# A change to a kernel

A Trainium2 kernel in raw Bass. Each change is traced through the code before it is run; then its result is given, and at the end why.

## The inputs

From the reference program:

~~~python
kernel_name = 'mk_prb_d2_jaxref_r8_669eb8'
~~~

The reference program's inputs, by name, type and shape:

~~~text
L0_attn_x: float32 [8, 256, 256]
L0_attn_Wqkv_w: float32 [288, 256]
L0_attn_Wqkv_b: float32 [288]
L0_attn_out_w: float32 [256, 256]
L0_attn_out_b: float32 [256]
L0_ffn_wq_gate: int32 [704, 256]
L0_ffn_s_gate: float32 [704]
L0_ffn_wq_up: int32 [704, 256]
L0_ffn_s_up: float32 [704]
L0_ffn_wq_down: int32 [256, 704]
L0_ffn_s_down: float32 [256]
L1_attn_wq_codes: float32 [256, 2048]
L1_attn_wq_scales: float32 [8, 2048]
L1_attn_bq: float32 [2048]
L1_attn_wk_codes: float32 [256, 2048]
L1_attn_wk_scales: float32 [8, 2048]
L1_attn_bk: float32 [2048]
L1_attn_wv_codes: float32 [256, 2048]
L1_attn_wv_scales: float32 [8, 2048]
L1_attn_bv: float32 [2048]
L1_attn_wo_codes: float32 [2048, 256]
L1_attn_wo_scales: float32 [64, 256]
L1_attn_bo: float32 [256]
L1_ffn_gate_w: float32 [16, 256]
L1_ffn_w1: float32 [16, 176, 256]
L1_ffn_w2: float32 [16, 256, 176]
L1_ffn_w3: float32 [16, 176, 256]
L1_ffn_sw1: float32 [352, 256]
L1_ffn_sw2: float32 [256, 352]
L1_ffn_sw3: float32 [352, 256]
~~~

## The kernel

This version passes the check below. Parts that the changes do not touch are left out, as marked.

~~~python
from contextlib import ExitStack
import numpy as np
import concourse.bass as bass
from concourse import mybir
F32 = mybir.dt.float32
R32 = mybir.dt.float32r
I32 = mybir.dt.int32
U32 = mybir.dt.uint32
ALU = mybir.AluOpType
ACT = mybir.ActivationFunctionType
AX = mybir.AxisListType
ds = bass.ds
P = 128
SEQS, SEQ, D = 8, 256, 256
TOKENS = SEQS * SEQ
DC = D // P
PAIR = 2 * SEQ
TURNS = TOKENS // PAIR
# ... lines 19 to 26 left out
FEAT = HEADS1 * HD1
BLOCK = 32
EXPERTS, INTER, SHARED = 16, 176, 352
ST = [min(m, SHARED - P) for m in range(0, SHARED, P)]
# ... lines 31 to 34 left out
    def __init__(self, sem, per_turn=0, head=0):
        self.sem, self.per_turn, self.head = sem, per_turn, head
    def at(self, turn, n):
        return turn * self.per_turn + (self.head + n)
def stage_layer0(nc, ctx, dram):
    QW = D + P + HD0
    V_AT = P - HD0
    DUP_H, DUP_S = 5 * P - HT[5], 2 * P - ST[2]
# ... lines 43 to 46 left out
    def sem(name):
        return ctx.enter_context(nc.semaphore(name))
    PC = 256
    CHUNKS = DC * FEAT // PC
# ... lines 51 to 56 left out
    w_s2 = [sb(f"w_s2{i}", [P, len(ST), D], R32) for i in range(2)]
    sT = [sb(f"sT{i}", [P, len(ST), PAIR], R32) for i in range(2)]
    qT = [t[:, 0:DC, :] for t in sT]
    xn1T = [sb(f"xn1T{i}", [P, DC, PAIR], R32) for i in range(2)]
    gated_s = sb("gated_s", [P, 2, PAIR])
# ... lines 62 to 81 left out
    k3 = sb("k3", [P, 2, SEQ], R32)
# ... lines 83 to 118 left out
    with ExitStack() as staging:
# ... lines 120 to 131 left out
        raw_s2 = stage("raw_s2", [P, len(ST), D])
# ... lines 133 to 220 left out
                act.activation(high, raw, ACT.Copy).then_inc(prep_act, 1)
        @block.vector
        def _(dve):
            dve.wait_ge(scales_in, 16)
            dve.tensor_scalar(block_scales[0:D // BLOCK, :], block_scales[0:D // BLOCK, :], HD1 ** -0.5, None, ALU.mult)\
                .then_inc(scaled, 1)
            dve.wait_ge(raw_in, FIRST)
            dve.tensor_scalar(w_gate[:], raw_int[:], ZERO_POINT, None, ALU.subtract).then_inc(prep_dve, 1)
            dve.wait_ge(raw_in, FIRST + 16)
            dve.tensor_scalar(w_up[:], raw_int[:], ZERO_POINT, None, ALU.subtract).then_inc(prep_dve, 1)
            dve.tensor_scalar(raw_qkv[:, :, 0:D], raw_qkv[:, :, 0:D], HD0 ** -0.5, None, ALU.mult).then_inc(prep_dve, 1)
            dve.wait_ge(columns_in, 16 * len(column_loads))
            dve.tensor_scalar(bq[:], bq[:], HD0 ** -0.5, None, ALU.mult).then_inc(prep_dve, 1)
            dve.wait_ge(const_ok, 7)
            dve.tensor_scalar(w_down[:], raw_down[:], ZERO_POINT, None, ALU.subtract).then_inc(prep_dve, 1)
            dve.tensor_scalar(half_gate[:], s_gate[:], 0.5, None, ALU.mult).then_inc(prep_dve, 1)
            dve.wait_ge(prep_dve, 6)
            dve.tensor_tensor(scale_h[:], half_gate[:], s_up[:], ALU.mult).then_inc(prep_dve, 1)
            for n, (raw, high, low) in enumerate(splits):
                dve.wait_ge(prep_act, 4 + n)
                dve.tensor_tensor(low, raw, high.bitcast(F32), ALU.subtract).then_inc(prep_dve, 1)
    assert nc.sbuf_base == region_stage
    nc.sbuf_base = region_top
    ps_m = [psum(f"ps_m{i}") for i in range(3)]
    ps_s = [psum(f"ps_s{i}") for i in range(2)]
    ps_t = psum("ps_t")
    ps_c = psum("ps_c")
    ps_b = psum("ps_b0")
    DC_HEADS = HEADS0 // DC
    def heads_of(j, nj):
        return [c * DC_HEADS + j + a for a in range(nj) for c in range(DC)]
    turn_units = []
    for s in range(2):
        turn_units += [(s, 0, j, 2) for j in range(0, DC_HEADS, 2)]
        turn_units += [(s, 1, j, 1) for j in range(DC_HEADS)]
    NU = len(turn_units)
    units = [(p, *u) for p in range(TURNS) for u in turn_units]
    ALL = len(units)
    group_end = [max(n for n, u in enumerate(turn_units) if u[:2] == (s, t)) for s in range(2) for t in range(2)]
    EARLY = 8
    NF = 2 * len(HT)
    front = [("xT", 0, 0), ("xT", 0, 1), ("q", 0, 0), ("q", 0, 1), ("kv", 0, 0), ("kv", 0, 1)] + [("ffn", 0, i) for i in range(EARLY)]
    SHARED_ITEMS = [("ffs", n) for n in range(2 * len(ST))] + [("close", 2 * len(ST))]
# ... lines 264 to 274 stand in the diff
        b = p * NU
        for n, i in zip(FFN_AT[p], range(EARLY if p == 0 else 0, NF + 1)):
            early[b + n].append(("ffn", p, i))
        if p:
            early[b + 3].append(("kv", p, 1))
# ... lines 280 to 286 stand in the diff
            ctx_at[b + n + 3] = ("ctx", p, i)
            ctx_high_at[b + n + 4] = (p, i)
            late[b + out].append(("out", p, i))
            xn1_at[b + normed] = (p, i)
            late[b + normed].append(("norm", p, i))
        for n, at in enumerate(BACK_AT[p]):
            back_at.setdefault(b + at, []).append((p, n))
    for g, item in ctx_at.items():
        early[g].append(item)
    for g in range(END):
        late[g].sort(key=lambda item: item[0] == "out")
    order = front + [i for a, b in zip(early, late) for i in a + b if i[0] != "ffn" or i[2] < NF]
    NI = len(order)
    number = {item: n for n, item in enumerate(order)}
# ... lines 301 to 307 stand in the diff
    def back_count(p, n):
        return BANKED * p + sum(kind != "close" for kind, _ in BACK[p][:n])
    def stats_of(i):
        return TP + i
    own = sem("dve_own")
    var_ok = sem("var_ok")
    half_ok = sem("half_ok")
    zero_ok = sem("zero_ok")
    cleared = sem("cleared")
    rstd_ok = sem("rstd_ok")
    ln_done = sem("ln_done")
# ... lines 319 to 325 stand in the diff
    p_ok = Signal(sem("p_ok"), head=2)
    t_full = Signal(sem("t_full"))
    t_high = Signal(sem("t_high"))
    t_low = Signal(sem("t_low"), head=1)
    pv_ok = Signal(sem("pv_ok"), head=2)
    rinv_ok = Signal(sem("rinv_ok"))
    wide_ok = Signal(sem("wide_ok"))
    ctx_high = Signal(sem("ctx_high"))
    ctx_low = Signal(sem("ctx_low"))
    norm1_ok = Signal(sem("norm1_ok"))
    h_high = Signal(sem("h_high"))
    h_low = Signal(sem("h_low"), head=2)
    b_full = Signal(sem("back_full"))
    b_act = Signal(sem("back_act"))
    b_done = Signal(sem("back_done"), head=1)
    hs_high = Signal(sem("hs_high"))
    hs_low = Signal(sem("hs_low"), head=2)
    x1_ok = Signal(sem("x1_ok"))
    xn1_out = Signal(sem("xn1_out"), 16)
    xT_out = Signal(sem("xT_out"), 32)
    x1_out = Signal(sem("x1_out"), 16)
    lg_out = Signal(sem("lg_out"), 16)
    w_in = [Signal(sem(f"w_in{i}"), 16 * 2) for i in range(2)]
    w_own = sem("w_own")
    w_done = sem("w_done")
    w_out = [Signal(sem(f"w_out{i}"), 32, 32) for i in range(2)]
    def sync(sp):
        def load_chunk(n):
            m, half, at = n // CHUNKS, n % CHUNKS // (CHUNKS // 2), n % (CHUNKS // 2) * PC
            sp.dma_start(codes[:, n % 2, :], dram["w_codes"][m, half, :, at:at + PC]).then_inc(w_in[n % 2].sem, 16)
            sp.dma_start(scales[:, n % 2, :], dram["scales"][m, half, :, at:at + PC].unsqueeze(1).to_broadcast([P // BLOCK, BLOCK, PC]))\
                .then_inc(w_in[n % 2].sem, 16)
        def chunk(n):
            m, half, h = n // CHUNKS, n % CHUNKS // (CHUNKS // 2), n % (CHUNKS // 2) * (PC // HD1)
            if n % 4 == 0:
                sp.dma_start(dram["xs"].rearrange("(u t p) n -> u p t n", u=4 * TURNS, p=P)[n // 4],
                             zeros[:].unsqueeze(1).to_broadcast([P, SLOT_TILES // (4 * TURNS), D])).then_inc(cleared, 16)
            sp.wait_ge(w_done, n + 1)
            for i in range(2):
                sp.dma_start(dram["w_head"][m, h:h + PC // HD1, :, i * D + half * HD1:i * D + (half + 1) * HD1].rearrange("h p n -> p h n"),
                             parts[i][:, n % 2, :].bitcast(F32).rearrange("p (h n) -> p h n", n=HD1)).then_inc(w_out[n % 2].sem, 16)
            if n + 2 < TURNS * CHUNKS:
# ... lines 368 to 382 stand in the diff
                sp.dma_start(q3[HD0 * r:HD0 * (r + 1), :, s * SEQ:(s + 1) * SEQ].bitcast(F32),
                             dram["q_scr"][i, :, s * SEQ:(s + 1) * SEQ].rearrange("(h d) t -> d h t", d=HD0)).then_inc(q3_got[s], 16)
        def store_normed(p):
            sp.wait_ge(item_done.sem, item_done.at(0, number["norm", p, TP - 1] + 1))
            sp.dma_start(dram["xn1"][p], xn1[:].rearrange("p t n -> p (t n)")).then_inc(xn1_out.sem, 16)
            for i in range(2):
                sp.dma_start(dram["xn1T"][2 * p + i], xn1T[i][:].bitcast(F32).rearrange("p c n -> p (c n)")).then_inc(xT_out.sem, 16)
        def store_sum(p):
            sp.wait_ge(b_done.sem, b_done.at(0, back_count(p, BACK[p].index(("sum", TP - 1)) + 1)))
            sp.dma_start(dram["x1"][p], x1[:].rearrange("p t n -> p (t n)")).then_inc(x1_out.sem, 16)
        def store_logits(p):
            sp.wait_ge(b_done.sem, b_done.at(0, back_count(p, BACK[p].index(("logit", 0)) + 1)))
            sp.dma_start(dram["logits"][p], lgT[:]).then_inc(lg_out.sem, 16)
        for i in range(2):
            sp.sem_inc(w_out[i].sem, 32)
        sp.wait_ge(zero_ok, 1)
# ... lines 399 to 425 stand in the diff
        for i in range(2):
            sp.wait_ge(w_out[i].sem, w_out[i].at(TURNS * CHUNKS // 2, 0))
        return store_normed, store_logits, store_sum
    def gpsimd(pool):
        pool.memset(zeros[:], 0.0).then_inc(zero_ok, 1)
        pool.memset(minus_half[:], -0.5).then_inc(half_ok, 1)
        pool.wait_ge(half_ok, 1)
        roots = [0]
        def inverse_root(at, k):
            roots[0] += 1
            pool.wait_ge(var_ok, roots[0])
            pool.tensor_tensor(rstd[:, at:at + k], var_eps[:, at:at + k], minus_half[:, at:at + k], ALU.pow).then_inc(rstd_ok, 1)
        def split(n):
            b = n % 2
            pool.wait_ge(w_in[b].sem, w_in[b].at(n // 2 + 1, 0))
            pool.wait_ge(w_out[b].sem, w_out[b].at(n // 2, 0))
            pool.tensor_tensor(parts[0][:, b, :], codes[:, b, :], scales[:, b, :], ALU.mult).then_inc(w_own, 1)
            pool.wait_ge(w_own, 2 * n + 1)
            pool.tensor_tensor(codes[:, b, :], codes[:, b, :], scales[:, b, :], ALU.mult).then_inc(w_own, 1)
            pool.wait_ge(w_own, 2 * n + 2)
            pool.tensor_tensor(parts[1][:, b, :], codes[:, b, :], parts[0][:, b, :].bitcast(F32), ALU.subtract).then_inc(w_done, 1)
# ... lines 447 to 461 stand in the diff
        lows(front)
        for g in range(END):
            p, n = divmod(g, NU)
            if g in ln_stats_at:
                inverse_root(ln_stats_at[g][1] * TP // 2, TP // 2)
            for kind, _, i in late[g - 1] if g else ():
# ... lines 468 to 479 stand in the diff
            p, s, t, j, nj = units[g]
            w = (t + 1) * P
            act.wait_ge(max_ok.sem, max_ok.at(0, g + 1))
            for a, h in enumerate(heads_of(j, nj)):
                last = act.activation(probs[:, g % 3, a * w:(a + 1) * w], ps_s[g % 2][:, a * w:(a + 1) * w], ACT.Exp,
                                      bias=neg_max[:, g % 2, a:a + 1], scale=1.0,
                                      accum_out=sums[:, 2 * s + t, h:h + 1])
            last.then_inc(p_ok.sem, 1)
        def high_probs(g):
            act.wait_ge(t_full.sem, t_full.at(0, g + 1))
            act.wait_ge(pv_ok.sem, pv_ok.at(0, g - 1))
            act.activation(pT[0][:, g % 2, :], ps_t[:], ACT.Copy).then_inc(t_high.sem, 1)
        def high_of(item, dst, src, bias=None):
            act.wait_ge(item_full.sem, item_full.at(0, number[item] + 1))
            if bias is None:
                act.activation(dst, src, ACT.Copy).then_inc(item_act.sem, 1)
            else:
                act.activation(dst, src, ACT.Identity, bias=bias).then_inc(item_act.sem, 1)
        def shared(p, n):
            kind, i = BACK[p][n]
            at = back_count(p, n)
            if (kind == "ffs" and i % 2 == 0 and i) or kind == "close":
# ... lines 502 to 508 stand in the diff
                act.wait_ge(b_full.sem, b_full.at(0, at + 1))
                act.wait_ge(hs_low.sem, hs_low.at(0, len(ST) * p + m - 1))
                act.activation(gated_s[:, m % 2, :], ps_b[:], ACT.Tanh, scale=0.5).then_inc(b_act.sem, 1)
        def ffn_parts(item):
            _, p, i = item
            m = i // 2
            if i % 2 == 0 and m:
                act.wait_ge(item_done.sem, item_done.at(0, number["ffn", p, i - 1] + 1))
                if m == 1 and p:
                    act.wait_ge(item_full.sem, item_full.at(0, number["out", p - 1, TP - 1] + 1))
                act.activation(hT[0][:, m - 1, :], gated[:, (m - 1) % 2, :], ACT.Copy).then_inc(h_high.sem, 1)
            if i % 2 == 0 and i < NF:
                act.wait_ge(item_full.sem, item_full.at(0, number[item] + 1))
                act.wait_ge(h_low.sem, h_low.at(0, len(HT) * p + m - 1))
                act.activation(gated[:, m % 2, :], bank(item)[:], ACT.Tanh, scale=half_gate[:, m:m + 1]).then_inc(item_act.sem, 1)
        def early_item(item):
            kind, p, i = item
            if kind == "xT":
                high_of(item, xnT[0][:, i, :], bank(item)[:])
            if kind == "q":
                high_of(item, qT[0][:, i, :], bank(item)[:], bq[:, i:i + 1])
            if kind == "kv":
                high_of(item, k3[0:48, i, :], bank(item)[0:48, 0:SEQ], bk[:])
            if kind == "ffn":
                ffn_parts(item)
            if kind == "ctx":
                high_of(item, rinv_t[:], bank(item)[:, 0:D])
        for item in front:
            early_item(item)
        def step(g):
            if 2 <= g < ALL + 2:
                high_probs(g - 2)
            if g < ALL:
                exps(g)
            if g in ctx_high_at:
                p, i = ctx_high_at[g]
                act.wait_ge(item_done.sem, item_done.at(0, number["ctx", p, i] + 1))
                act.activation(cT[0][:, i, :, :].rearrange("p c n -> p (c n)"), ctx_f[:], ACT.Copy).then_inc(ctx_high.sem, 1)
            for item in early[g]:
                early_item(item)
            for at in back_at.get(g, ()):
                shared(*at)
            if g in sums_at:
                p, i = sums_at[g]
                act.wait_ge(rinv_ok.sem, rinv_ok.at(0, TP * p + i + 1))
                act.activation(rinv_wide[:].rearrange("p (h d) -> p h d", h=HEADS0),
                               rinv[:].unsqueeze(2).to_broadcast([P, HEADS0, HD0]), ACT.Copy).then_inc(wide_ok.sem, 1)
            for item in late[g]:
                kind, p, i = item
                if kind == "norm":
                    if i == 0:
                        act.wait_ge(xT_out.sem, xT_out.at(p, 0))
                    high_of(item, xn1T[0][:, :, i * P:(i + 1) * P], bank(item)[:, 0:D].rearrange("p (c n) -> p c n", c=DC))
        for g in range(ALL):
            step(g)
        return step
    def vector(dve):
# ... lines 566 to 571 stand in the diff
            ins.then_inc(own, 1)
        def settle():
            dve.wait_ge(own, linked[0])
        def link(ins):
            count(ins)
            settle()
        def statistics(at, xs):
            for t, x in enumerate(xs):
                count(dve.bn_stats(stats[:, at + t, :], x))
            settle()
            for t in range(len(xs)):
                count(dve.bn_aggr(mv[:, at + t, :], stats[:, at + t, :]))
            settle()
            dve.tensor_scalar(var_eps[:, at:at + len(xs)], mv[:, at:at + len(xs), 1], EPS, None, ALU.add).then_inc(var_ok, 1)
        roots = [0]
        def normalise(at, xs, outs, done):
            roots[0] += 1
            dve.wait_ge(rstd_ok, roots[0])
            for t, (x, out) in enumerate(zip(xs, outs)):
                dve.tensor_scalar(out, x, mv[:, at + t, 0:1], rstd[:, at + t:at + t + 1], ALU.subtract, ALU.mult).then_inc(done, 1)
        def tiles_of(t):
            return [t[:, i, :] for i in range(TP)]
        def low_of(item, dst, src, high, bias=None):
            dve.wait_ge(item_act.sem, item_act.at(0, act_number[item] + 1))
            if bias is None:
                dve.tensor_tensor(dst, src, high.bitcast(F32), ALU.subtract).then_inc(item_done.sem, 1)
            else:
                dve.scalar_tensor_tensor(out=dst, in0=src, scalar=bias, in1=high.bitcast(F32), op0=ALU.add,
                                         op1=ALU.subtract).then_inc(item_done.sem, 1)
        def ffn_tile(item):
            _, p, i = item
            m = i // 2
            if i == NF:
                return
            if i % 2 == 0:
                dve.wait_ge(item_act.sem, item_act.at(0, act_number[item] + 1))
                dve.scalar_tensor_tensor(out=gated[:, m % 2, :], in0=gated[:, m % 2, :], scalar=1.0, in1=bank(item)[:],
                                         op0=ALU.add, op1=ALU.mult).then_inc(item_done.sem, 1)
            else:
                dve.wait_ge(item_full.sem, item_full.at(0, number[item] + 1))
                dve.wait_ge(item_done.sem, item_done.at(0, number[item]))
                dve.scalar_tensor_tensor(out=gated[:, m % 2, :], in0=bank(item)[:], scalar=scale_h[:, m:m + 1], in1=gated[:, m % 2, :],
                                         op0=ALU.mult, op1=ALU.mult).then_inc(item_done.sem, 1)
# ... lines 615 to 620 stand in the diff
                dve.scalar_tensor_tensor(out=gated_s[:, m % 2, :], in0=gated_s[:, m % 2, :], scalar=1.0, in1=ps_b[:],
                                         op0=ALU.add, op1=ALU.mult).then_inc(b_done.sem, 1)
            if kind == "ffs" and i % 2 == 1:
                m = i // 2
                dve.wait_ge(b_full.sem, b_full.at(0, at + 1))
                dve.wait_ge(b_done.sem, b_done.at(0, at))
                dve.scalar_tensor_tensor(out=gated_s[:, m % 2, :], in0=ps_b[:], scalar=0.5, in1=gated_s[:, m % 2, :],
                                         op0=ALU.mult, op1=ALU.mult).then_inc(b_done.sem, 1)
            if kind == "logit":
                dve.wait_ge(b_full.sem, b_full.at(0, at + 1))
                dve.wait_ge(lg_out.sem, lg_out.at(p, 0))
                dve.tensor_copy(lgT[:], ps_b[0:2 * EXPERTS, :]).then_inc(b_done.sem, 1)
            if kind == "sum":
                dve.wait_ge(b_full.sem, b_full.at(0, at + 1))
                dve.tensor_tensor(x1[:, i, :], x1[:, i, :], ps_b[:, 0:D], ALU.add).then_inc(b_done.sem, 1)
        def keys_values(item):
            s, out = item[2], bank(item)
            dve.wait_ge(item_act.sem, item_act.at(0, act_number[item] + 1))
            dve.scalar_tensor_tensor(out=k3[32:48, s, :], in0=out[32:48, 0:SEQ], scalar=bk[32:48, :],
                                     in1=k3[32:48, s, :].bitcast(F32), op0=ALU.add, op1=ALU.subtract)
            by_part = out[:, SEQ:SEQ + 4 * HD0].rearrange("p (t i d) -> p i t d", t=2, i=2)
            link(dve.tensor_tensor(vf[:, s], by_part[:, 0], bv[:], ALU.add))
            link(dve.tensor_tensor(vf[:, s], vf[:, s], by_part[:, 1], ALU.add))
            v_high, v_low = (v_wide[:, i * TP * P:(i + 1) * TP * P].rearrange("p (t n) -> p t n", n=P)[:, 2 * s:2 * s + 2, V_AT:]
                             for i in range(2))
            link(dve.tensor_copy(v_high, vf[:, s]))
            dve.tensor_tensor(v_low, vf[:, s], v_high.bitcast(F32), ALU.subtract).then_inc(item_done.sem, 1)
        def early_item(item):
            kind, p, i = item
            if kind == "xT":
                low_of(item, xnT[1][:, i, :], bank(item)[:], xnT[0][:, i, :])
            if kind == "q":
                low_of(item, qT[1][:, i, :], bank(item)[:], qT[0][:, i, :], bq[:, i:i + 1])
            if kind == "kv":
                keys_values(item)
            if kind == "ffn":
                ffn_tile(item)
        def context(item):
            _, p, i = item
            dve.wait_ge(pv_ok.sem, pv_ok.at(0, p * NU + group_end[i] + 1))
            dve.wait_ge(item_act.sem, item_act.at(0, act_number[item] + 1))
            dve.tensor_tensor(ctx_f[:], ps_c[:, 0:D], rinv_t[:], ALU.mult).then_inc(item_done.sem, 1)
        def residual(item):
            _, p, i = item
            dve.wait_ge(item_full.sem, item_full.at(0, number[item] + 1))
            link(dve.tensor_tensor(both_f[:], bank(item)[:, D:2 * D], s_down[:], ALU.mult))
            dve.tensor_tensor(both_f[:], bank(item)[:, 0:D], both_f[:], ALU.add).then_inc(item_done.sem, 1)
        def residual_sum(item):
            _, p, i = item
            dve.wait_ge(item_done.sem, item_done.at(0, number[item] + 1))
# ... lines 671 to 678 left out
        for item in front:
            early_item(item)
        def step(g):
# ... lines 682 to 686 left out
            if 2 <= g < ALL + 2:
                dve.wait_ge(t_high.sem, t_high.at(0, g - 1))
                dve.tensor_tensor(pT[1][:, g % 2, :], ps_t[:], pT[0][:, g % 2, :].bitcast(F32), ALU.subtract)\
# ... lines 690 to 693 left out
            if g in sums_at:
                p, i = sums_at[g]
                dve.wait_ge(p_ok.sem, p_ok.at(0, p * NU + group_end[i] + 1))
                dve.reciprocal(rinv[:], sums[:, i, :]).then_inc(rinv_ok.sem, 1)
            if g in ctx_high_at:
                p, i = ctx_high_at[g]
                dve.wait_ge(ctx_high.sem, ctx_high.at(0, TP * p + i + 1))
                dve.tensor_tensor(cT[1][:, i, :, :].rearrange("p c n -> p (c n)"), ctx_f[:],
                                  cT[0][:, i, :, :].rearrange("p c n -> p (c n)").bitcast(F32), ALU.subtract).then_inc(ctx_low.sem, 1)
# ... lines 703 to 713 left out
            for at in back_at.get(g, ()):
# ... lines 715 to 731 left out
    def tensor(pe):
        pe.sem_inc(pv_ok.sem, 2)
# ... lines 734 to 737 left out
        def shared(p, n):
            kind, i = BACK[p][n]
            if kind == "close":
                return
            if n == 0:
                pe.wait_ge(item_done.sem, item_done.at(0, number["norm", p, TP - 1] + 1))
            if BACK[p][n] == ("sum", 0):
                pe.wait_ge(hs_low.sem, hs_low.at(0, len(ST) * (p + 1)))
            pe.wait_ge(b_done.sem, b_done.at(0, back_count(p, n)))
            if kind == "ffs":
                at = (i % 2) * SHARED + ST[i // 2]
# ... lines 749 to 755 left out
            else:
                for m in range(len(ST)):
                    last = product3(ps_b[:, 0:D], [x[:, m, i * P:(i + 1) * P] for x in sT], [w[:, m, :] for w in w_s2],
                                    m == 0, m == len(ST) - 1)
            last.then_inc(b_full.sem, 1)
        def begin(item):
            if number[item] >= LAST:
                pe.wait_ge(item_done.sem, item_done.at(0, number[item]))
            else:
                pe.wait_ge(item_done.sem, item_done.at(0, number[item] + 1 - len(ps_m)))
# ... lines 766 to 768 left out
        def scores(g):
# ... lines 770 to 773 left out
            if t == 0 and j == 0:
                pe.wait_ge(item_done.sem, item_done.at(0, number["kv", p, s] + 1))
# ... lines 776 to 789 left out
        def context(g):
            p, s, t, j, nj = units[g]
            pe.wait_ge(t_low.sem, t_low.at(0, g + 1))
            if j == 0 and (p or s or t):
                before = ("ctx", p, 2 * s + t - 1) if s or t else ("ctx", p - 1, TP - 1)
                pe.wait_ge(item_done.sem, item_done.at(0, number[before] + 1))
# ... lines 796 to 806 left out
        def item_work(item):
            kind, p, i = item
            if item == ("q", p, 0):
                pe.wait_ge(item_done.sem, item_done.at(0, number["xT", p, DC - 1] + 1))
# ... lines 811 to 819 left out
            if kind == "xT":
# ... lines 821 to 828 left out
            if kind == "kv":
                for c in range(DC):
                    product3(out[:, 0:SEQ], [w[:, c, D:D + P] for w in w_qkv],
                             [x[:, c, i * SEQ:(i + 1) * SEQ] for x in xnT], c == 0, False)
                for t in range(2):
                    for c in range(DC):
                        for a in range(2):
                            last = pe.matmul(out[:, SEQ + t * 2 * HD0:SEQ + (t + 1) * 2 * HD0],
# ... lines 837 to 861 left out
        for item in front:
            item_work(item)
        def step(g):
# ... lines 865 to 868 left out
            for item in early[g]:
                if item[0] != "ffn" or item[2] < NF:
                    item_work(item)
            for at in back_at.get(g, ()):
                shared(*at)
            if 3 <= g < ALL + 3:
                context(g - 3)
            for item in late[g]:
                item_work(item)
        for g in range(ALL):
            step(g)
        return step
    return dict(sync=sync, gpsimd=gpsimd, scalar=scalar, vector=vector, tensor=tensor, steps=ALL, flushed=END,
                banks=(ps_m, ps_s, ps_t, ps_c, ps_b), ident=ident, columns=columns, neg_max=neg_max_a, sums=sums_a,
                regions=(region_back, region_main, region_heads, region_top),
                items=(item_done.sem, item_done.at(0, LAST), item_done.at(0, LAST + 1), item_done.at(0, NI)),
                exps=(p_ok.sem, p_ok.at(0, ALL)), halves=(t_low.sem, t_low.at(0, ALL)),
                back=(b_done.sem, b_done.at(0, BANKED * TURNS)),
                logits_out=(lg_out.sem, lg_out.at(TURNS, 0)), sums_out=(x1_out.sem, x1_out.at(TURNS, 0)),
                normed_out=(xn1_out.sem, xn1_out.at(TURNS, 0)), turned_out=(xT_out.sem, xT_out.at(TURNS, 0)))
W_HEAD = 2 * D
HALF = INTER // 2
TOP_K = 2
SLOT_TILES = -(-(TOP_K * TOKENS + EXPERTS * (P - 1)) // P)
SLOT_TILES += SLOT_TILES % 2
SLOTS = SLOT_TILES * P
def stage_second(nc, ctx, dram, layer):
    H = HEADS1
    G = TURNS * H
    FIRST_EXPERT = 16
    FIRST_ROUTE = 3
    LAST_ROUTE = FIRST_ROUTE + 8
    RANK_STEP = FIRST_ROUTE + 3
    RING = 4
    UP = DC * 2 * INTER
    DOWN = 2 * D
    V_PIECES = ((0, 2), (2, 6), (6, 10), (10, H))
    O_PIECES = ((0, 4), (4, 8), (8, 12), (12, H))
    def phase(n):
        kind = "XDHU"[n % 4]
        j = (n - {"X": 0, "U": 3, "H": 6, "D": 9}[kind]) // 4
        return (kind, j) if 0 <= j < SLOT_TILES else (None, 0)
# ... lines 911 to 918 stand in the diff
    def sb(name, shape, dt=F32):
        return nc.alloc_sbuf_tensor(name, shape, dt)
    def sem(name):
        return ctx.enter_context(nc.semaphore(name))
    region_back, region_main, region_heads, region_top = layer["regions"]
    ident, columns, neg_max, sums = layer["ident"], layer["columns"], layer["neg_max"], layer["sums"]
    nc.sbuf_base = region_main
    w_qk = [sb(f"w_qk{a}", [P, 2, W_HEAD], R32) for a in range(2)]
    xT = [[sb(f"xTa0_{i}", [P, DC, PAIR], R32) for i in range(2)]]
    w_v = [sb(f"w_v{i}", [P, DC, FEAT], R32) for i in range(2)]
    assert nc.sbuf_base == region_heads
    qT = [sb(f"qTa{i}", [P, PAIR], R32) for i in range(2)]
    kT = [sb(f"kTa{i}", [P, PAIR], R32) for i in range(2)]
    v = [sb(f"v{i}", [P, TP, 2 * HD1], R32) for i in range(2)]
    probs = sb("probs_a", [P, 2, 2, SEQ])
    pT = [sb(f"pTa{i}", [P, 2, 512], R32) for i in range(2)]
    oT = [sb(f"oT{i}", [P, PAIR], R32) for i in range(2)]
    xT.append([sb(f"xTa1_{i}", [P, DC, PAIR], R32) for i in range(2)])
    w_out = [sb(f"w_out{i}", [P, 2, H // 2 * D], R32) for i in range(2)]
    rows = sb("rows_s", [P, TILES, D])
    ex = [rows[:, k * RING:(k + 1) * RING, :] for k in range(TOP_K)]
    region_sums = nc.sbuf_base
    xe = sb("xe", [P, TILES, D])
    nc.sbuf_base = region_sums
    lgT = sb("lgT_r", [2 * EXPERTS, TOKENS])
    nc.sbuf_base = region_back
    bo = sb("bo_wide", [P, D])
    slots = [sb(f"slot{k}", [P, TILES], I32) for k in range(TOP_K)]
    weight = [sb(f"weight{k}", [P, TILES]) for k in range(TOP_K)]
    expert = sb("expert", [1, SLOT_TILES], I32)
    region_experts = nc.sbuf_base
    lg_high = sb("lg_high", [P, TILES, EXPERTS])
    lg = sb("lg_r", [P, TILES, EXPERTS])
    work = [sb(f"work{i}", [P, TILES, EXPERTS]) for i in range(2)]
    chance = sb("probs_r", [P, TILES, EXPERTS])
    masks = [sb(f"mask{i}", [P, TILES, EXPERTS]) for i in range(TOP_K)]
    chosen = sb("chosen", [P, TILES, EXPERTS], R32)
    rank = sb("rank", [P, TILES, EXPERTS])
    totals = [sb(f"totals{i}", [P, TILES, EXPERTS]) for i in range(2)]
    row = sb("row_r", [P, TILES])
    falling = sb("falling", [P, EXPERTS])
    place = sb("place", [P, TILES])
    counts_i = sb("counts_i", [P, EXPERTS], I32)
# ... lines 962 to 969 left out
    before = sb("before", [P, P], R32)
    all_f = sb("all_f", [P, P])
    ones = sb("ones_r2", [P, P], R32)
    assert nc.sbuf_base <= region_main
# ... lines 974 to 985 left out
    assert nc.sbuf_base <= region_main
    (bank_q, bank_k, bank_y), ps_s, ps_t0, ps_t1, ps_y0 = layer["banks"]
# ... lines 988 to 1020 left out
    def _(sp):
        store_normed, store_logits, store_sum = layer["sync"](sp)
        def load_head(g):
            sp.dma_start(w_qk[g % 2][:].bitcast(F32), dram["w_head"][0:2, g % H].rearrange("m p n -> p m n")).then_inc(w_got[g % 2], 16)
        def load_x(u):
            for i in range(2):
                sp.dma_start(xT[u % 2][i][:].bitcast(F32).rearrange("p c n -> p (c n)"), dram["xn1T"][2 * u + i]).then_inc(x_got[u % 2], 16)
# ... lines 1028 to 1065 left out
        for g in range(G):
# ... lines 1067 to 1069 left out
            if g == 0:
                store_normed(TURNS - 1)
                sp.wait_ge(layer["items"][0], layer["items"][3])
                resident(w_out, 3, *O_PIECES[0], o_got[0])
                resident(w_v, 2, *V_PIECES[1], v_got[1])
            if g == 1:
                store_logits(TURNS - 1)
                sp.wait_ge(*layer["logits_out"])
# ... lines 1078 to 1088 left out
            if g == 6:
                sp.wait_ge(*layer["normed_out"])
                sp.wait_ge(*layer["turned_out"])
                sp.dma_start(rows[:].rearrange("p (u t) n -> p u (t n)", u=TURNS), dram["xn1"].rearrange("u p n -> p u n")).then_inc(rows_got, 16)
            if g == 7:
                sp.wait_ge(*layer["sums_out"])
# ... lines 1095 to 1119 left out
    def _(pool):
        layer["gpsimd"](pool)
        pool.wait_ge(*layer["back"])
# ... lines 1123 to 1140 left out
        for j in range(SLOT_TILES):
            b = j % 2
            pool.wait_ge(up_high, j + 1)
            pool.tensor_tensor(we_up[1][:, b, :], raw_up[:, b, :], we_up[0][:, b, :].bitcast(F32), ALU.subtract).then_inc(up_ok, 1)
# ... lines 1145 to 1149 left out
            pool.tensor_tensor(we_down[1][:, b, :], raw_down[:, b, :], we_down[0][:, b, :].bitcast(F32), ALU.subtract)\
# ... lines 1151 to 1177 left out
    def _(act):
        l0_step = layer["scalar"](act)
        l0_step(layer["steps"])
# ... lines 1181 to 1209 left out
        for g in range(G + 1):
            now, back, odd, h = g < G, g >= 1, g % 2, g % H
            E = FIRST_EXPERT <= g < G
            if now:
                act.wait_ge(q_full, g + 1)
                act.activation(qT[0][:], bank_q[:], ACT.Identity, bias=columns[:, 0, h:h + 1]).then_inc(q_high, 1)
# ... lines 1216 to 1235 left out
            if now:
                for s in range(2):
                    act.wait_ge(max_ok, 2 * g + s + 1)
                    for t in range(2):
                        last = act.activation(probs[:, s, t, :], ps_s[s][:, t * SEQ:(t + 1) * SEQ], ACT.Exp,
# ... lines 1241 to 1266 left out
    def _(dve):
        l0_step = layer["vector"](dve)
        dve.wait_ge(cols_got, 16)
        dve.tensor_scalar(columns[:, 0, :], columns[:, 0, :], HD1 ** -0.5, None, ALU.mult).then_inc(cols_ok, 1)
        def low(dst, src, high, bias, signal):
            dve.scalar_tensor_tensor(out=dst, in0=src, scalar=bias, in1=high.bitcast(F32), op0=ALU.add,
                                     op1=ALU.subtract).then_inc(signal, 1)
        def after_slot(n):
            kind, j = phase(n)
            if kind == "X":
                dve.wait_ge(ex_high, j + 1)
                dve.tensor_tensor(xeT[1][:], slot_bank(n)[:, 0:D], xeT[0][:].bitcast(F32), ALU.subtract).then_inc(ex_low, 1)
# ... lines 1279 to 1285 left out
            if kind == "H":
                dve.wait_ge(h_high, j + 1)
                dve.tensor_tensor(hT[1][:], slot_bank(n)[0:HALF, 0:2 * P], hT[0][:].bitcast(F32), ALU.subtract).then_inc(h_low, 1)
        def take_v(g):
            a = g % 2
            dve.wait_ge(v_high, g + 1)
            dve.tensor_tensor(v[1][:, 2 * a:2 * a + 2, :].rearrange("p t n -> p (t n)"), (bank_k, bank_q)[a][:],
                              v[0][:, 2 * a:2 * a + 2, :].rearrange("p t n -> p (t n)").bitcast(F32), ALU.subtract)\
                .then_inc(v_done, 1)
        steps = [0]
        def link(ins):
            steps[0] += 1
            ins.then_inc(own, 1)
            dve.wait_ge(own, steps[0])
# ... lines 1300 to 1329 left out
        def routing(part):
            if part == 0:
# ... lines 1332 to 1334 left out
                dve.tensor_tensor(work[0][:], lg[:], wide(row[:]), ALU.subtract).then_inc(shifted, 1)
# ... lines 1336 to 1351 left out
            if part == 7:
# ... lines 1353 to 1356 left out
                link(dve.tensor_tensor(flat(rank), flat(rank), flat(totals[0]), ALU.subtract))
# ... lines 1358 to 1374 left out
            if part == 13:
                link(dve.tensor_tensor(first[:], ends[1][:], tiles_f[:], ALU.subtract))
# ... lines 1377 to 1387 left out
        l0_step(layer["steps"])
        for g in range(G + 2):
            now, back, odd, h = g < G, 1 <= g <= G, g % 2, g % H
            E = FIRST_EXPERT <= g < G
            if now:
                dve.wait_ge(q_high, g + 1)
                low(qT[1][:], bank_q[:], qT[0][:], columns[:, 0, h:h + 1], q_done)
# ... lines 1395 to 1402 left out
            if back:
                for s in range(2):
                    dve.wait_ge(t_high, 2 * (g - 1) + s + 1)
                    dve.tensor_tensor(pT[1][:, s, :], ps_t[s][:], pT[0][:, s, :].bitcast(F32), ALU.subtract).then_inc(t_low, 1)
# ... lines 1407 to 1422 left out
            if now:
# ... lines 1424 to 1429 left out
                for s in range(2):
# ... lines 1431 to 1433 left out
                    dve.tensor_tensor(probs[:, s], probs[:, s], ps_s[s][:, 0:2].unsqueeze(2).to_broadcast([P, 2, SEQ]), ALU.mult)\
# ... lines 1435 to 1452 left out
    def _(pe):
# ... lines 1454 to 1457 left out
        def project(out, g, m, signal):
            for c in range(DC):
                w = [w_qk[g % 2][:, m, i * D + c * HD1:i * D + (c + 1) * HD1] for i in range(2)]
                last = product3(out[:], w, [x[:, c, :] for x in xT[g // H % 2]], c == 0, c == DC - 1)
            last.then_inc(signal, 1)
        def project_v(g):
# ... lines 1464 to 1472 left out
            for n in range(2):
                t = 2 * a + n
                for c in range(DC):
                    last = product3((bank_k, bank_q)[a][:, n * 2 * HD1:(n + 1) * 2 * HD1], [x[:, c, t * P:(t + 1) * P] for x in xT[g // H % 2]],
# ... lines 1477 to 1516 left out
        l0_step = layer["tensor"](pe)
        l0_step(layer["steps"])
        for g in range(G + 2):
            now, back, odd, h = g < G, 1 <= g <= G, g % 2, g % H
            E = FIRST_EXPERT <= g < G
            if now:
# ... lines 1523 to 1529 left out
                if g == 0:
                    pe.wait_ge(layer["items"][0], layer["items"][1])
# ... lines 1532 to 1545 left out
            if back:
                for s in range(2):
# ... lines 1548 to 1552 left out
                    if g == 1 and s == 0:
                        pe.wait_ge(*layer["halves"])
                    if g == 1 and s == 1:
                        pe.wait_ge(layer["items"][0], layer["items"][2])
# ... lines 1557 to 1581 left out
            if g >= 2:
# ... lines 1583 to 1586 left out
                if y == 0:
                    pe.wait_ge(*layer["back"])
                    pe.wait_ge(layer["items"][0], layer["items"][3])
# ... lines 1590 to 1596 left out
            if now:
                pe.wait_ge(k_done, g + 1)
                if g == 0:
                    pe.wait_ge(*layer["exps"])
                for s in range(2):
# ... lines 1602 to 1607 left out
                    for t in range(2):
                        last = product3(ps_s[s][:, t * SEQ:(t + 1) * SEQ],
                                        [x[:, (2 * s + t) * P:(2 * s + t + 1) * P] for x in qT],
                                        [x[:, s * SEQ:(s + 1) * SEQ] for x in kT], True, True)
# ... lines 1612 to 1618 left out
            if back:
                b = 1 - odd
                pe.wait_ge(v_done, g + odd)
                for s in range(2):
                    pe.wait_ge(t_low, 2 * (g - 1) + s + 1)
                    for k in range(2):
                        last = product3(ps_t[0][:, s * SEQ:(s + 1) * SEQ], [x[:, 2 * s + k, b * HD1:(b + 1) * HD1] for x in v],
                                        [x[:, s, k * SEQ:(k + 1) * SEQ] for x in pT], k == 0, k == 1)
# ... lines 1627 to 1651 left out
def program(nc, dram):
    for name, shape, dt in (
        ("q_scr", [2, D, PAIR], F32),
# ... lines 1655 to 1663 left out
        dram[name] = nc.dram_tensor("d_" + name, shape, dt, kind="Internal").ap()
# ... lines 1665 to 1694 left out
    arrays, dram = {}, {}
# ... lines 1696 to 1698 left out
        dram[name] = nc.dram_tensor(f"in_{name}", a.shape, _mybir.dt.from_np(a.dtype), kind="ExternalInput").ap()
# ... lines 1700 to 1705 left out
~~~

## The check

Each version is built for the chip and then run in the instruction-level simulator with its race detector on. The run must end, and the outputs must be finite and agree with the reference within bounds. A version can fail by a data race, a semaphore race, a deadlock, NaN or inf, wrong values, a read of memory that it has not written, or a refusal by the build. The simulator fills memory that was never written with NaN and refuses most reads of bytes that still belong to an earlier tile.

## Change 1, to the kernel above

~~~diff
--- before.py
+++ after.py
@@ -264,11 +264,11 @@
     BACK = [SHARED_ITEMS + [("sum", i) for i in range(TP)] + [("logit", 0)] for p in range(TURNS - 1)]
     BACK.append([("logit", 0)] + SHARED_ITEMS + [("sum", i) for i in range(TP)])
     BANKED = len(BACK[0]) - 1
-    END = (TURNS - 1) * NU + 29 + len(BACK[-1])
-    FFN_AT = [(3, 5, 7, 9, 11)] + [(0, 1, 5, 6, 7, 8, 10, 11, 12, 13, 14, 15, 16)] * (TURNS - 1)
-    OUT_AT = [(14, 18, 23, 28)] + [(18, 21, 23, 28)] * (TURNS - 2) + [(17, 19, 21, 27)]
-    NORM_AT = [tuple(n + 2 for n in OUT_AT[p]) for p in range(TURNS - 1)] + [(19, 21, 23, 28)]
-    BACK_AT = [(31, 32, 33, 34, 35, 36, 37, 37, 38, 39, 40, 41)] * (TURNS - 1) + [tuple(29 + n for n in range(len(BACK[-1])))]
+    END = (TURNS - 1) * NU + 30 + len(BACK[-1])
+    FFN_AT = [(3, 5, 7, 9, 11)] + [(1, 2, 5, 6, 7, 8, 10, 11, 12, 13, 14, 15, 16)] * (TURNS - 1)
+    OUT_AT = [(14, 18, 24, 28)] + [(20, 22, 24, 28)] * (TURNS - 2) + [(17, 19, 21, 28)]
+    NORM_AT = [(17, 21, 27, 30)] + [(23, 25, 27, 30)] * (TURNS - 2) + [(19, 22, 23, 29)]
+    BACK_AT = [(31, 32, 33, 34, 35, 36, 37, 38, 39, 40, 41, 47)] * (TURNS - 1) + [tuple(30 + n for n in range(len(BACK[-1])))]
     early, late = [[] for _ in range(END)], [[] for _ in range(END)]
     back_at, sums_at, ctx_at, ctx_high_at, xn1_at, ln_stats_at, ln_at = {}, {}, {}, {}, {}, {}, {}
     for p in range(TURNS):
@@ -280,7 +280,7 @@
         if p + 1 < TURNS:
             for half in range(2):
                 ln_stats_at[b + 11 + half] = ln_at[b + 14 + half] = (p + 1, half)
-            for n, item in zip((17, 17, 19, 20, 22), (("xT", p + 1, 0), ("xT", p + 1, 1), ("q", p + 1, 0), ("q", p + 1, 1), ("kv", p + 1, 0))):
+            for n, item in zip((16, 16, 18, 19, 21), (("xT", p + 1, 0), ("xT", p + 1, 1), ("q", p + 1, 0), ("q", p + 1, 1), ("kv", p + 1, 0))):
                 early[b + n].append(item)
         for i, (n, out, normed) in enumerate(zip(group_end, OUT_AT[p], NORM_AT[p])):
             sums_at[b + n + 2] = (p, i)
@@ -301,7 +301,9 @@
     acted = [i for i in order if i[0] in ("xT", "q", "kv", "ctx", "norm") or (i[0] == "ffn" and i[2] % 2 == 0)]
     act_number = {item: n for n, item in enumerate(acted)}
     LAST = NI - 3
-    def chunk_of(n):
+    def chunk_of(p, n):
+        if p == TURNS - 1:
+            return n if n < CHUNKS else None
         return None if n % 3 == 2 else n // 3 * 2 + n % 3
     def bank(item):
         return ps_m[-1 if number[item] >= LAST else number[item] % len(ps_m)]
@@ -319,7 +321,7 @@
     item_full = Signal(sem("item_full"))
     item_act = Signal(sem("item_act"))
     item_done = Signal(sem("item_done"), head=len(ps_m))
-    q_out = sem("q_out")
+    q_out = [sem(f"q_out{s}") for s in range(2)]
     q3_got = [sem(f"q3_got{s}") for s in range(2)]
     s_full = Signal(sem("s_full"))
     max_ok = Signal(sem("max_ok"))
@@ -368,15 +370,16 @@
                 load_chunk(n + 2)
         def load_x(p):
             sp.dma_start(x_in[:, p % 2, :, :], dram["x"].rearrange("(u t p) n -> u p t n", t=TP, p=P)[p]).then_inc(x_got, 16)
-        def store_q(p):
-            sp.wait_ge(item_done.sem, item_done.at(0, number["q", p, DC - 1] + 1))
+        def store_q(p, c):
+            sp.wait_ge(item_done.sem, item_done.at(0, number["q", p, c] + 1))
             if p:
                 sp.wait_ge(q3_got[1], 48 * p)
-            for c in range(DC):
+            for s in range(2):
                 for i in range(2):
-                    sp.dma_start(dram["q_scr"][i, c * P:(c + 1) * P, :], qT[i][:, c, :].bitcast(F32)).then_inc(q_out, 16)
-            sp.wait_ge(q_out, 32 * DC * (p + 1))
+                    sp.dma_start(dram["q_scr"][i, c * P:(c + 1) * P, s * SEQ:(s + 1) * SEQ],
+                                 qT[i][:, c, s * SEQ:(s + 1) * SEQ].bitcast(F32)).then_inc(q_out[s], 16)
         def load_q(p, s):
+            sp.wait_ge(q_out[s], 32 * DC * (p + 1))
             if p:
                 sp.wait_ge(s_full.sem, s_full.at(0, (p - 1) * NU + (s + 1) * NU // 2))
             for r, i in enumerate((0, 1, 0)):
@@ -399,27 +402,29 @@
         for n in range(2):
             load_chunk(n)
         load_x(1)
-        store_q(0)
+        for c in range(DC):
+            store_q(0, c)
         load_q(0, 0)
         load_q(0, 1)
         for g in range(ALL):
             p, n = divmod(g, NU)
             if n == 0 and p:
                 load_q(p, 1)
-            if chunk_of(n) is not None:
-                chunk(p * CHUNKS + chunk_of(n))
+            if chunk_of(p, n) is not None:
+                chunk(p * CHUNKS + chunk_of(p, n))
             if n == 5 and 0 < p < TURNS - 1:
                 sp.wait_ge(x1_ok.sem, x1_ok.at(0, TP * p))
                 load_x(p + 1)
             if n == 8 and p:
                 store_normed(p - 1)
-            if n == 17 and p:
+            if n == 18 and p:
                 store_sum(p - 1)
-            if n == 18 and p:
+            if n in (19, 20) and p + 1 < TURNS:
+                store_q(p + 1, n - 19)
+            if n == 20 and p + 1 < TURNS:
+                load_q(p + 1, 0)
+            if n == 23 and p:
                 store_logits(p - 1)
-            if n == 20 and p + 1 < TURNS:
-                store_q(p + 1)
-                load_q(p + 1, 0)
         sp.wait_ge(item_done.sem, item_done.at(0, number["ffn", TURNS - 1, NF - 1] + 1))
         sp.wait_ge(h_low.sem, h_low.at(0, len(HT) * TURNS))
         sp.wait_ge(cleared, 64 * TURNS)
@@ -447,15 +452,11 @@
         def hidden_low(p, m):
             pool.wait_ge(h_high.sem, h_high.at(0, len(HT) * p + m + 1))
             pool.tensor_tensor(hT[1][:, m, :], gated[:, m % 2, :], hT[0][:, m, :].bitcast(F32), ALU.subtract).then_inc(h_low.sem, 1)
-        def shared_low(p, m):
-            pool.wait_ge(hs_high.sem, hs_high.at(0, len(ST) * p + m + 1))
-            pool.tensor_tensor(sT[1][:, m, :], gated_s[:, m % 2, :], sT[0][:, m, :].bitcast(F32), ALU.subtract).then_inc(hs_low.sem, 1)
         def lows(items):
             for kind, p, i in items:
                 if kind == "ffn" and i % 2 == 0 and i:
                     hidden_low(p, i // 2 - 1)
         pool.sem_inc(h_low.sem, 2)
-        pool.sem_inc(hs_low.sem, 2)
         inverse_root(0, TP)
         for n in range(2):
             split(n)
@@ -468,12 +469,8 @@
                 if kind == "out":
                     inverse_root(stats_of(i), 1)
             lows(early[g])
-            for q, k in back_at.get(g, ()):
-                kind, i = BACK[q][k]
-                if (kind == "ffs" and i % 2 == 0 and i) or kind == "close":
-                    shared_low(q, i // 2 - 1)
-            if p < TURNS and chunk_of(n) is not None and p * CHUNKS + chunk_of(n) >= 2:
-                split(p * CHUNKS + chunk_of(n))
+            if p < TURNS and chunk_of(p, n) is not None and p * CHUNKS + chunk_of(p, n) >= 2:
+                split(p * CHUNKS + chunk_of(p, n))
     def scalar(act):
         act.sem_inc(p_ok.sem, 2)
         def exps(g):
@@ -502,7 +499,8 @@
                 m = i // 2 - 1
                 act.wait_ge(b_done.sem, b_done.at(0, at))
                 if m == 0:
-                    act.wait_ge(q_out, min(p + 1, TURNS) * 32 * DC)
+                    for s in range(2):
+                        act.wait_ge(q_out[s], min(p + 1, TURNS) * 32 * DC)
                 act.activation(sT[0][:, m, :], gated_s[:, m % 2, :], ACT.Copy).then_inc(hs_high.sem, 1)
             if kind == "ffs" and i % 2 == 0:
                 m = i // 2
@@ -566,6 +564,7 @@
         dve.sem_inc(item_done.sem, len(ps_m))
         dve.sem_inc(t_low.sem, 1)
         dve.sem_inc(b_done.sem, 1)
+        dve.sem_inc(hs_low.sem, 2)
         linked = [0]
         def count(ins):
             linked[0] += 1
@@ -615,6 +614,11 @@
         def shared(p, n):
             kind, i = BACK[p][n]
             at = back_count(p, n)
+            if (kind == "ffs" and i % 2 == 0 and i) or kind == "close":
+                m = i // 2 - 1
+                dve.wait_ge(hs_high.sem, hs_high.at(0, len(ST) * p + m + 1))
+                dve.tensor_tensor(sT[1][:, m, :], gated_s[:, m % 2, :], sT[0][:, m, :].bitcast(F32), ALU.subtract)\
+                    .then_inc(hs_low.sem, 1)
             if kind == "ffs" and i % 2 == 0:
                 m = i // 2
                 dve.wait_ge(b_act.sem, b_act.at(0, len(ST) * p + m + 1))
@@ -911,8 +915,8 @@
     def slot(g, i):
         return 12 * ((g - FIRST_EXPERT) // 2) + 6 * (g % 2) + i
     FLUSH = {(0, 0): (1,), (0, 1): (2,), (0, 3): (3,), (0, 5): (4,), (1, 0): (5,), (1, 1): (6,), (1, 2): (7,), (1, 3): (8,),
-             (1, 4): (9,), (1, 5): (10,), (2, 0): (11,), (2, 1): (12, 13), (2, 2): (14, 15, 16)}
-    assert layer["steps"] + 17 == layer["flushed"]
+             (1, 4): (9,), (1, 5): (10,), (2, 0): (11,), (2, 1): (12, 13), (2, 2): (14, 15, 16), (2, 3): (17,)}
+    assert layer["steps"] + 18 == layer["flushed"]
     def flush(step, g, i):
         for n in FLUSH.get((g, i), ()):
             step(layer["steps"] + n)
~~~

### Trace

1. Diff, in order.
   - Schedule tables: END, FFN_AT, OUT_AT, NORM_AT and BACK_AT change. The logit of turns 0 to 2 moves from step 41 to 47, and the last turn's back part starts at 30.
   - The xT/q/kv items of the next turn each move one step earlier.
   - `chunk_of(p, n)`: the last turn takes 16 chunks in its first 16 steps.
   - `q_out` becomes two semaphores. `store_q` runs per c, split by s, and `load_q` does the wait.
   - SP order: `store_sum` at 18, `store_q` at 19 and 20, `store_logits` at 23.
   - `shared_low` moves from GpSimd to VectorE, with its `hs_low` head of 2.
   - ScalarE waits on both `q_out`.
   - FLUSH gains (2,3): (17,), and the assertion becomes 18.

2. Constants. TURNS is 4. The printed use of HEADS0 and HD0 (48 rows of `k3` for three parts, so HD0 = 16) gives DC_HEADS = 8, NU = 24, ALL = 96 and `group_end` = [3, 11, 15, 23]. ST is [0, 128, 224], so SHARED_ITEMS has 7 entries and BACK[p] has 12. END = 72+30+12 = 114 = 96+18, so the assertion holds. Flush steps 1 to 17 are all listed. Whether every engine calls `flush(.., 2, 3)` before the waits on `layer["back"]` stands in left-out lines.

3. Chunks. The old map gives 16 values over 24 steps. The new one gives n = 0..15 in turn 3, so chunks 48..63. SP and GpSimd use the same function, so the `w_done` and `w_in` counts agree.

4. `q_out` counts. Each `store_q(p, c)` adds 2×16 to each half, so a turn adds 64 = 32·DC per half. `load_q` waits for 64(p+1). The two c transfers share a semaphore, but only the full total is awaited, which agrees with the Trainium skill's DMA page that only the full count means the data landed.

5. Does ScalarE's write of `sT[0][:, 0, :]` at step 9 of turn 1 race with the s = 1 stores of q for turn 1? `qT` is `sT[:, 0:DC]`. ScalarE waits only for `min(p + 1, TURNS) * 32 * DC` = 64, while those stores bring `q_out[1]` to 128. Formerly SP waited for all stores before `load_q(1, 0)`. Now the s = 1 wait stands in `load_q(1, 1)` at n = 0 of turn 1. After it SP issues `load_chunk(18)`; GpSimd's `split(18)` at step 3 waits on that load, then `hidden_low(1, 0)` at step 5 raises `h_low`, and ScalarE's ffn item 4 at step 7 waits for `h_low.at(0, 7)`. That precedes step 9. In turn 3, chunk 50 at step 2 does the same. The order exists, by a long chain.

6. q(p+1, 0) at step 18 overwrites `sT`; sum 3 of the previous turn reads it at step 17. TensorE does sum 3 before q, and ScalarE writes only after `item_full` of q. Matmuls finish in program order per the TensorE page of the Trainium skill, so this holds.

7. `shared_low` on VectorE. It waits `hs_high` for 3p+m+1, raised by ScalarE after it waited `b_done`; thus VectorE's own earlier write of `gated_s` is complete. ScalarE's tanh needs `hs_low` 3p+m−1 with head 2, so m = 2 needs the low part of m = 0, done at item ffs2. The sum waits 3(p+1), met by close. All operands are in SBUF at partition 0, the two inputs fp32 and the output float32r. No cycle appears.

8. xT of the next turn at step 16: ffn item 11 is at 15, and item 12 has no matmul. ScalarE's write of `xnT` waits `item_full` of xT, behind ffn 11 on TensorE.

9. Item order at the end: ctx at 26, out at 28, norm at 29 are still the last three, so LAST = NI−3 names the same three items. Stats and roots: in turn 3, outs 17, 19, 21, 28 give roots at 18, 20, 22, 29, with norms at 19, 22, 23, 29. The order agrees.

10. `xn1T` lifetime. It has one copy (two tiles, high and low). Norm(p, i) writes columns i·128..i·128+127 of it. The back part reads it; the logit's matmul is in left-out lines, but its result `ps_b[0:2 * EXPERTS, :]` has 512 token columns, and when it is first (n == 0) TensorE waits for norm (p, TP−1), so its tokens come from `xn1T`. Does a logit read always precede the next turn's norm?
   - p = 0: logit at 47, which is step 23 of turn 1; norm(1, 0) is in `late[23]`. TensorE runs `back_at` before `late`, and ScalarE waits `item_full` of the norm. Safe.
   - p = 1 into turn 2: the same, 23 against 23.
   - p = 2 into turn 3: logit at 48+47 = 95, step 23. But NORM_AT[3] is (19, 22, 23, 29): norm(3, 0) at 91 and norm(3, 1) at 94 come before it. Formerly the logit stood at step 17, before 19.

11. What stops ScalarE at 91? Only `xT_out.at(p, 0)`, the store of the transposed rows, and `item_full` of the norm. Neither waits for the logit. So turn 2's logits are computed with columns 0..127 of turn 3, and wrong routing follows.

12. Are those writes at least ordered with the logit? Norm(3, 0): items follow as norm0, out1 (step 19), out2 (21), norm1 (22). `begin(norm1)` waits `number + 1 - 3`, so norm0 is done. For norm1 the next `begin` is norm2's, in `late[95]`, after the logit. The logit itself waits only `b_done.at(0, back_count(2, 11))`, met at step 89. The other steps of TensorE before `back_at[95]` concern scores and probabilities. ScalarE's `high_probs(g - 2)` and `context(g - 3)` suggest unit 93 is transposed there, needing `t_low` of unit 92, which VectorE raises early in step 94, before that step's late norm work; exps 93 and 94 also precede norm1 on ScalarE. The exact waits are in left-out lines. On the printed ones nothing orders the ScalarE and VectorE writes of `xn1T[..][:, :, 128:256]` with TensorE's read in the logit.

13. Weighing. The fault is the turn-2 logit at step 95 against norm(3, 0) and norm(3, 1) at 91 and 94. The tile 0 overwrite would give wrong values at the end on every schedule. The unordered write of tile 1 meets the race detector during the run, before outputs are compared, so a data race on `xn1T` is expected first, with wrong values as the alternative if a hidden wait orders tile 1. The unseen flush positions are a lesser risk of a hang.

Verdict before the run: it fails with a data race (chance of passing: 7 in 100).

### Result

The version failed with a data race.

~~~text
RaceCondition: Single-core race (core 0)
WRITE(xn1T0) without proper synchronization with prior op READ(xn1T0) which is PE instruction #2247, but this WRITE is only synchronized with PE instructions through #2239.
Prior Instruction I-12592 :  PE Matmult wait:S[back_done]>=33 out=[dt.float32@ps_b0_set:[[512, 128], [1, 512]]] in=[dt.float32r@xn1T0_set:[[1024, 128], [1, 512]], dt.float32r@w_gate1_set:[[256, 128], [1, 128]]] start_tensor_calc=True stop_tensor_calc=False tile_size=(128, 128) tile_position=(0, 0) 
Current Instruction I-4694 : ACT Activation wait:S[item_full]>=116 out=[dt.float32r@xn1T0_set+128:[[1024, 128], [512, 2], [1, 128]]] in=[dt.float32@ps_m1_set:[[512, 128], [1, 256]], 0, 1, 0] func=ActivationFunctionType.Copy  update:S[item_act]++1
~~~

## Trying a fix

Steps 10 to 13 found this. The prior Matmult's `back_done`>=33 is 1 + `back_count(2, 11)`: turn 2's logit, step 95. The current Activation's `item_full`>=116 is norm(3, 1), item 115, step 94. The logit needs a step before turn 3's first norm.

~~~diff
--- before.py
+++ after.py
@@ -269,5 +269,5 @@
     OUT_AT = [(14, 18, 24, 28)] + [(20, 22, 24, 28)] * (TURNS - 2) + [(17, 19, 21, 28)]
     NORM_AT = [(17, 21, 27, 30)] + [(23, 25, 27, 30)] * (TURNS - 2) + [(19, 22, 23, 29)]
-    BACK_AT = [(31, 32, 33, 34, 35, 36, 37, 38, 39, 40, 41, 47)] * (TURNS - 1) + [tuple(30 + n for n in range(len(BACK[-1])))]
+    BACK_AT = [(31, 32, 33, 34, 35, 36, 37, 38, 39, 40, 41, 47)] * (TURNS - 2) + [(31, 32, 33, 34, 35, 36, 37, 38, 39, 40, 41, 42)] + [tuple(30 + n for n in range(len(BACK[-1])))]
     early, late = [[] for _ in range(END)], [[] for _ in range(END)]
     back_at, sums_at, ctx_at, ctx_high_at, xn1_at, ln_stats_at, ln_at = {}, {}, {}, {}, {}, {}, {}
~~~

Turn 2's logit moves to step 90, after sum 3 at 89 and before norm(3, 0) at 91. ScalarE's `item_full` wait then follows TensorE's logit reads, and VectorE's low write follows ScalarE. The back order and every count stay, and `store_logits(2)` only finds its result earlier. Turns 0 and 1 keep 47, where `back_at` precedes the norm. The main risk is a fault in the last turn or the flush, after the point that the run reached. Chance of passing: 77 in 100.

The patched version deadlocked.

~~~text
DeadlockException: Deadlock detected!
simulate(): machine quiescent with 34 timeline(s) still parked — deadlock:
  core 0 I-12892: parked on SemWait { wait: SyncWait { sync_type: semaphore, id: 141, ant_name: Some("back_done"), wait_mode: sem_ge_imm, wait_value: Some(45), wait_reg: None }, receive_overhead_ns: 12 }
  core 0 I-3008: parked on SemWait { wait: SyncWait { sync_type: semaphore, id: 141, ant_name: Some("back_done"), wait_mode: sem_ge_imm, wait_value: Some(45), wait_reg: None }, receive_overhead_ns: 35 }
  core 0 I-3009: parked on DeviceAcquire { device: Engine { engine: Pool, component: WAIT_STAGE }, role: OTHER, parts: DeviceParts { mask: 65535, mode: 0 } }
  core 0 I-3010: parked on DeviceAcquire { device: Engine { engine: Pool, component: WAIT_STAGE }, role: OTHER, parts: DeviceParts { mask: 65535, mode: 0 } }
[cut]
~~~

### A second try, on top of the first

The race is gone; a deadlock that it hid now shows, the flush risk left open in steps 2 and 13. Both printed waits want `back_done`>=45, which is 1 + `BANKED * TURNS` = 1 + 44: `layer["back"]`. I-3008 is likely GpSimd's wait, with Pool's next instructions queued behind it, and I-12892 likely TensorE's at `y == 0`; the list is cut. Increment 44 belongs to sum 3 of the last turn, `72 + 30 + 11` = 113, which is flush step 17. The change put that step at `(2, 3)`. Formerly sum 3 was flush step 16 at `(2, 2)`, and the kernel passed, so `(2, 2)` precedes TensorE's wait. At `(2, 3)` TensorE likely waits for a sum that it issues only afterwards. A repair must run step 17 at `(2, 2)` on every engine.

~~~diff
--- before.py
+++ after.py
@@ -916,5 +916,5 @@
         return 12 * ((g - FIRST_EXPERT) // 2) + 6 * (g % 2) + i
     FLUSH = {(0, 0): (1,), (0, 1): (2,), (0, 3): (3,), (0, 5): (4,), (1, 0): (5,), (1, 1): (6,), (1, 2): (7,), (1, 3): (8,),
-             (1, 4): (9,), (1, 5): (10,), (2, 0): (11,), (2, 1): (12, 13), (2, 2): (14, 15, 16), (2, 3): (17,)}
+             (1, 4): (9,), (1, 5): (10,), (2, 0): (11,), (2, 1): (12, 13), (2, 2): (14, 15, 16, 17)}
     assert layer["steps"] + 18 == layer["flushed"]
     def flush(step, g, i):
~~~

All 17 flush steps still run in order, and step 17 now stands where sum 3 stood in the passing kernel, ahead of TensorE's wait for the back part. TensorE's sum 3 waits for VectorE's sum 2, which VectorE reaches in its own flush at the same point, so no new cycle is expected. Step 17 holds only that sum, and the total stays 44. What remains is a fault in the second stage behind this hang, which no run of this version has reached. Chance of passing: 85 in 100.

The patched version passed the check.

The pass confirms both edits together: turn 2's logit at step 90 and flush step 17 at `(2, 2)`; no chip ran the patched version. They cure the race and the deadlock, giving up the later logit in turn 2 and the `(2, 3)` slot. "must run step 17 at `(2, 2)`" is too narrow: any slot that keeps the order and precedes TensorE's wait supplies it. Where that wait stands was a guess at left-out lines.

## Why change 1 failed

The bytes of a single-copy tile may take a new turn's data only once every read of those bytes in the old turn is done. For TensorE's reads the printed code gives that through order alone: ScalarE's `item_full` wait covers TensorE's work up to the norm's own matmul. Before the change the logit stood at 41, step 89, ahead of both norms, and was covered.

The second fault has its own rule: an engine must issue all of its own work on which a count depends before it waits for that count. In the passing kernel the last flushed step stood at `(2, 2)`; the added step went one slot later, and the count could not be completed.

A chip is exposed to the race too: the Trainium skill's architecture page calls unsynchronised access to one memory a real hazard. By the printed waits tile 0 would also be overwritten before the read (the message does not report it). The deciding order comes from the code; the message confirms the pair.

The trace in hindsight. The forecast was right. Steps 10 to 12 decided it, and the message confirms their logit and their second tile.

Step 8 is false for turn 0: "ffn item 11 is at 15" holds in turns 1 to 3, but turn 0 has it at 9; its conclusion stands.

Step 12 guessed at left-out waits; the result settles that none orders the tile 1 write after the read. The wrong values that steps 11 and 13 expect from the tile 0 overwrite were not shown, since the run ended at the race, before outputs were compared; the patched version lacks that overwrite, with the logit at 90 before 91.

The first failure left step 2's doubt about flush placement open. The run after the first try bore it out: with the race gone, the version hung, so what step 13 calls a "lesser risk of a hang" was a second fault.

To carry over. When a schedule table moves a reader of a single-copy buffer, compare its new step with the next turn's first writer for every turn, above all where one turn has its own table row. When the table grows by a step, check that every engine still runs that step before its wait for the total.
